# A change to a kernel

A Trainium2 kernel in raw Bass. Each change is traced through the code before it is run; then its result is given, and at the end why.

## The inputs

From the reference program:

~~~python
kernel_name = 'mk_gnn_ffn_d1_gnn_r8_481e9d'
~~~

The reference program's inputs, by name, type and shape:

~~~text
x: float32 [12500, 256]
src: int32 [200000]
dst: int32 [200000]
edge_weight: float32 [200000]
L0_gnn_W1: float32 [256, 256]
L0_gnn_b1: float32 [256]
L0_gnn_W2: float32 [256, 256]
L0_gnn_b2: float32 [256]
L0_ffn_W1: float32 [256, 1024]
L0_ffn_b1: float32 [1024]
L0_ffn_Wg: float32 [1024, 8]
L0_ffn_bg: float32 [8]
L0_ffn_Wd: float32 [8, 1024, 256]
L0_ffn_bd: float32 [8, 256]
~~~

## The kernel

This version passes the check below. Parts that the changes do not touch are left out, as marked.

~~~python
import concourse.bass as bass
from concourse import mybir
from contextlib import ExitStack
P = 128
def bass_gnn_then_routed_ffn(
    nc: bass.Bass,
    x: bass.AP,
    src: bass.AP,
    dst: bass.AP,
    edge_weight: bass.AP,
    gnn_W1: bass.AP,
    gnn_b1: bass.AP,
    gnn_W2: bass.AP,
    gnn_b2: bass.AP,
    ffn_W1: bass.AP,
    ffn_b1: bass.AP,
    ffn_Wg: bass.AP,
    ffn_bg: bass.AP,
    ffn_Wd: bass.AP,
    ffn_bd: bass.AP,
    out: bass.AP,
):
    f32, i32 = mybir.dt.float32, mybir.dt.int32
    ALU, ACT, AX = mybir.AluOpType, mybir.ActivationFunctionType, mybir.AxisListType
    N, C = x.shape
    E = dst.shape[0]
    HID = ffn_W1.shape[1]
    NX = ffn_Wg.shape[1]
    KC = C // P
    KH = HID // P
    T = 4
    GE = T * P
    W = 96
    SLOTS = 8
    HALF = SLOTS // 2
    ITERS = -(-E // (GE * SLOTS))
    NG = ITERS * SLOTS
    NH = NG // HALF
    NB = -(-N // P)
    LAST = N - (NB - 1) * P
    NPAD = NB * P
    DEPTH = 3
    AGG = NPAD + W
    GCH = -(-NG // P)
    TBL = NG + 8
    FULL_ROWS = E // GE
    LAST_EDGES = E - FULL_ROWS * GE
    BODY = (GCH - 1) * P
    TAILG = NG - BODY
    NT = NB + NX - 1
    REG = NPAD + NX * P
    QB = 4
    PAY = HID + C
    FAR = float(1 << 22)
    EPS = 1e-5
    KWIN = (N - 1) // W
    LNC = NB // T
    LNI = LNC // SLOTS
    LTAIL = NB - LNC * T
    assert NX * REG < (1 << 22) and NT * P <= REG and 0 < TAILG <= 32 and FULL_ROWS > BODY
    assert LNC == LNI * SLOTS and LTAIL == 2 and NT % QB == 1 and NB % 2 == 0 and NH < P
    xn_d = nc.dram_tensor("xn_scratch", [N, C], f32, kind="Internal").ap()
    h1_d = nc.dram_tensor("h1_scratch", [NPAD, C], f32, kind="Internal").ap()
    pay_d = nc.dram_tensor("pay_scratch", [NPAD, PAY], f32, kind="Internal").ap()
    list_d = nc.dram_tensor("list_scratch", [NX * REG, 2], i32, kind="Internal").ap()
    gtab_d = nc.dram_tensor("group_scratch", [2, GCH * P], i32, kind="Internal").ap()
    ctx = ExitStack()
    with ctx:
        def sb(name, shape, dt=f32):
            return ctx.enter_context(nc.sbuf_tensor(name, shape, dt))
        def ps(name, shape):
            return ctx.enter_context(nc.psum_tensor(name, shape, f32))
        def sem(name):
            return ctx.enter_context(nc.semaphore(name))
        aggT = sb("aggT", [P, KC, AGG])
# ... lines 76 to 80 left out
        S = sb("S", [P, 2, T, W])
# ... lines 82 to 87 left out
        w1 = sb("w1", [P, KC, HID])
        wgate = sb("wgate", [P, KH, NX])
        b1col = sb("b1col", [P, KH])
        brow = sb("brow", [1, 2 * C + NX])
        ident = sb("ident", [P, P])
        ones = sb("ones", [P, P])
        before = sb("before", [P, P])
# ... lines 95 to 100 left out
        zeros = sb("zeros", [P, KC, P])
# ... lines 102 to 105 left out
        HT = work[:, 0:HID].rearrange("p (k n) -> p k n", k=KH)
        hid = work[:, HID:2 * HID].rearrange("p (k n) -> p k n", k=KH)
        payh = work[:, 2 * HID:3 * HID]
        w0 = 3 * HID
        xnT = work[:, w0:w0 + C].rearrange("p (k n) -> p k n", k=KC)
        xn2, x1, xb = (work[:, w0 + C * n:w0 + C * (n + 1)] for n in (1, 2, 3))
        helu, hout = payh[:, 0:C], payh[:, C:2 * C]
        eneg = sb("eneg", [P, C])
        esum = sb("esum", [P, C])
        bstat = sb("bstat", [P, 6])
        bmv = sb("bmv", [P, 2])
        bstd = sb("bstd", [P, 2])
        LG = sb("LG", [P, NB + DEPTH, NX])
        epsc = sb("epsc", [P, 1])
# ... lines 120 to 129 left out
        RW = GCH * GE
        def table(n, dt=f32):
            v = flat[:, n * RW:(n + 1) * RW]
            return (v if dt is f32 else v.bitcast(dt)).rearrange("p (c e) -> p c e", c=GCH)
        rdst_i, rsrc_i, rwgt, rdst, rsrc, rrel = table(0, i32), table(1, i32), table(2), table(3), table(4), table(5)
        def gvec(n, dt=f32):
            v = flat[:, 6 * RW + n * GCH:6 * RW + (n + 1) * GCH]
            return v if dt is f32 else v.bitcast(dt)
        def grow(n, dt=f32):
            v = work[0:1, n * GCH * P:(n + 1) * GCH * P]
            return v if dt is f32 else v.bitcast(dt)
        rflat = rows[:, :, :, :].rearrange("p s t c -> p (s t c)")
        def gate(n):
            return rflat[:, n * NB * NX:(n + 1) * NB * NX].rearrange("p (b e) -> p b e", e=NX)
        def per_node(n):
            return rflat[:, 7 * NB * NX + n * NB:7 * NB * NX + (n + 1) * NB]
# ... lines 146 to 151 left out
        HTx = work[:, 0:2 * HID].rearrange("p (b k n) -> p b k n", b=2, k=KH)
        assert o2 + QB * C + QB * PAY <= KC * AGG and 6 * RW + 8 * GCH <= KC * AGG
        assert 8 * GCH * P <= 16 * C and 7 * NB * NX + 12 * NB <= SLOTS * T * C
        pA = ps("pA", [P, 2, 512])
        pZ = ps("pZ", [P, 512])
        pT = ps("pT", [P, 512])
        pB = ps("pB", [P, 1024])
        pC = ps("pC", [P, 1024])
        pOV = pZ[:, C:C + KC * W]
        pLG = pT[:, C:C + NX]
        block = ctx.enter_context(nc.Block())
        s_held = {e.engine: sem(f"held_{n}") for n, e in
                  (("sync", nc.sync), ("pool", nc.gpsimd), ("dve", nc.vector), ("act", nc.scalar))}
        s_const = sem("constants_ready")
        NCONST = 12
        s_rows_clear = sem("edge_rows_padded")
# ... lines 168 to 188 left out
        s_blkclear = sem("aggT_block_cleared")
# ... lines 190 to 197 left out
        s_ovc = [sem(f"overflow_window_moved_{l}") for l in range(2)]
        s_stage = [sem(f"block_staged_{l}") for l in range(2)]
        s_z = [sem(f"Z_ready_{l}") for l in range(2)]
        s_zexp = [sem(f"Z_exp_ready_{l}") for l in range(2)]
        s_zneg = [sem(f"Z_negative_part_{l}") for l in range(2)]
        s_elu = [sem(f"elu_ready_{l}") for l in range(2)]
        s_free = [sem(f"elu_store_done_{l}") for l in range(2)]
        s_eln = [sem(f"elu_step_{l}") for l in range(2)]
        s_h1st = sem("h1_stored")
        s_x1st = sem("x1_stored")
        s_xb = sem("x_block_loaded")
        s_tick = sem("dve_tick_step")
        s_var2 = sem("block_variance_ready")
        s_std2 = sem("block_std_ready")
        s_xn2 = sem("block_normalised")
        s_xT = sem("block_transposed")
        s_xTc = sem("block_transpose_copied")
        s_hT = sem("hidden_ready")
        s_hb = sem("hidden_biased")
        s_gelu = sem("hidden_activated")
        s_log = sem("logits_ready")
        s_lg = sem("logits_copied")
        s_hback = sem("hidden_transposed_back")
        s_payc = sem("hidden_rows_copied")
        s_payst = sem("hidden_rows_stored")
        s_payfree = sem("hidden_rows_store_done")
# ... lines 224 to 242 left out
        def need(eng, semaphore, value):
            if isinstance(value, int) and value < 1:
                return
            eng.wait_ge(semaphore, value)
        def hold(eng, semaphore, value):
            if isinstance(value, int) and value < 1:
                return
            eng.wait_ge(semaphore, value)
            if not isinstance(value, int):
                eng.sem_inc(s_held[eng.engine], 1)
        class Steps:
            def __init__(self, eng, semaphore):
                self.eng, self.sem, self.base, self.n = eng, semaphore, 0, 0
            def then(self, ins, own=False):
                self.n += 1
                ins.then_inc(self.sem, 1)
                (hold if own else need)(self.eng, self.sem, self.base + self.n)
        def within(value, low, high):
            return nc.s_assert_within(value, low, high, skip_runtime_bounds_check_because=
                                      "windows end at the group's largest dst, which is below the number of nodes")
        def runs(eng, count):
            yield 0
            with eng.Fori(1, count - 1) as i:
                yield i
            yield count - 1
        def ticks(eng, h, tick):
            g = HALF * h + HALF - 2
            start = eng.value_load(regs[0:1, bass.ds(g, 1), 3], min_val=0, max_val=NB)
            end = eng.value_load(regs[0:1, bass.ds(g + 1, 1), 3], min_val=0, max_val=NB)
            with eng.If(start < end):
                with eng.Fori(start, end) as j:
                    tick(nc.s_assert_within(j, 0, NB - 1, skip_runtime_bounds_check_because=
                                            "the table's last end is the number of blocks"))
        @block.sync
        def _(sp):
            def x_chunk(c):
                return x[bass.ds(c * (T * P), T * P), :].rearrange("(t p) f -> p t f", p=P)
            def xn_chunk(c):
                return xn_d[bass.ds(c * (T * P), T * P), :].rearrange("(t p) f -> p t f", p=P)
            AHEAD = SLOTS - 2
# ... lines 283 to 294 left out
            for i in runs(sp, LNI):
                for s in range(SLOTS):
                    c = SLOTS * i + s
                    to = (s + AHEAD) % SLOTS
                    if not isinstance(i, int) or c + AHEAD <= LNC:
                        need(sp, s_xst[to], 16 * (i + 1 if s >= 2 else i))
                        if isinstance(i, int) and c + AHEAD == LNC:
                            sp.dma_start(rows[:, to, 0, :], x[LNC * T * P:(NB - 1) * P, :]).then_inc(s_xin[to], 16)
                            sp.dma_start(rows[0:LAST, to, 1, :], x[(NB - 1) * P:N, :]).then_inc(s_xin[to], 16)
                        else:
                            sp.dma_start(rows[:, to, :, :], x_chunk(c + AHEAD)).then_inc(s_xin[to], 16)
# ... lines 306 to 311 left out
            sp.dma_start(xn_d[LNC * T * P:(NB - 1) * P, :], rows[:, 0, 0, :]).then_inc(s_xst[0], 16)
            sp.dma_start(xn_d[(NB - 1) * P:N, :], rows[0:LAST, 0, 1, :]).then_inc(s_xst[0], 16)
            for to, frm in ((wg1, gnn_W1), (wg2, gnn_W2), (w1, ffn_W1), (wgate, ffn_Wg)):
                sp.dma_start(to[:, :, :], frm.rearrange("(k p) n -> p k n", p=P)).then_inc(s_w, 16)
            for at, frm in ((0, gnn_b1), (C, gnn_b2), (2 * C, ffn_bg)):
                sp.dma_start(brow[0:1, at:at + frm.shape[0]], frm.rearrange("(a n) -> a n", a=1)).then_inc(s_w, 16)
            with nc.allow_non_contiguous_dma(reason="1024 bias values, once"):
                sp.dma_start(b1col[:, :], ffn_b1.rearrange("(k p) -> p k", p=P)).then_inc(s_w, 16)
            sp.wait_ge(s_const, NCONST)
            for e in range(NX):
                sp.dma_start(list_d[e * REG:(e + 1) * REG, :].rearrange("(p n) a -> p n a", p=P), fill[:, :, :])\
                  .then_inc(s_fill, 16)
            sp.sem_inc(s_free[0], 1)
            with sp.Fori(0, NB) as b:
                sp.wait_ge(s_elu[0], b + 2)
                sp.dma_start(h1_d[bass.ds(b * P, P), :], hout).then_inc(s_h1st, 16)
                sp.wait_ge(s_h1st, 16 * (b + 1))
                sp.sem_inc(s_free[0], 1)
            sp.sem_inc(s_free[1], 1)
            sp.sem_inc(s_payfree, 1)
            sp.wait_ge(s_elu[1], 1)
            sp.dma_start(xb, x[0:P, :]).then_inc(s_xb, 16)
            def hidden_rows(b):
                sp.wait_ge(s_payc, b + DEPTH + 2)
                sp.dma_start(pay_d[bass.ds(b * P, P), 0:HID], payh).then_inc(s_payst, 16)
                sp.wait_ge(s_payst, 16 * (b + 1))
                sp.sem_inc(s_payfree, 1)
            def x1_rows(b, nxt):
                sp.wait_ge(s_elu[1], b + 2)
                sp.dma_start(pay_d[bass.ds(b * P, P), HID:PAY], x1).then_inc(s_x1st, 16)
                if nxt:
                    nxt()
                sp.wait_ge(s_x1st, 16 * (b + 1))
                sp.sem_inc(s_free[1], 1)
            def load_x(b):
                sp.dma_start(xb, x[bass.ds(b * P, P), :]).then_inc(s_xb, 16)
            for b in range(DEPTH):
                x1_rows(b, lambda: load_x(b + 1))
                sp.wait_ge(s_payc, b + 2)
                sp.sem_inc(s_payfree, 1)
            with sp.Fori(DEPTH, NB - 2) as b:
                x1_rows(b, lambda: load_x(b + 1))
                hidden_rows(b - DEPTH)
            x1_rows(NB - 2, lambda: sp.dma_start(xb[0:LAST, :], x[(NB - 1) * P:N, :]).then_inc(s_xb, 16))
            hidden_rows(NB - 2 - DEPTH)
            x1_rows(NB - 1, None)
            for b in range(NB - 1 - DEPTH, NB):
                hidden_rows(b)
            sp.wait_ge(s_stage[1], NB + 1)
            for k in range(KH):
                sp.dma_start(wdk[:, k, :].rearrange("p (x c) -> p x c", x=NX),
                             ffn_Wd[:, k * P:(k + 1) * P, :].rearrange("x p c -> p x c")).then_inc(s_wd, 16)
            sp.dma_start(bd, ffn_bd.rearrange("x (a c) -> a (x c)", a=1)).then_inc(s_wd, 16)
            def load_ids(t, q):
                at = sp.value_load(etab[0:1, 1, bass.ds(t, 1)], min_val=0, max_val=NX * REG - P)
                sp.dma_start(ids[:, q, :], list_d[bass.ds(at, P), :]).then_inc(s_ids[q], 16)
# ... lines 368 to 382 left out
        def _(pool):
# ... lines 384 to 394 left out
            for to, pattern, base, per_lane in ((iota_w, [[1, W]], 0, 0), (woff, [[W, KWIN + 1]], 0, 0),
                                                (prefer, [[-1, NX]], NX, 0), (first, [[REG, NX]], 0, 0),
                                                (tnum, [[1, NT]], 0, 0), (node, [[P, NB]], 0, 1)):
                pool.iota(to[:, :], pattern, base=base, channel_multiplier=per_lane,
                          allow_small_or_imprecise_dtypes=True).then_inc(s_const, 1)
            pool.memset(fill[:, :, 0], N).then_inc(s_const, 1)
            pool.memset(fill[:, :, 1], 0).then_inc(s_const, 1)
            pool.memset(zeros[:, :, :], 0.0).then_inc(s_const, 1)
            pool.wait_ge(s_gvec, 1)
            with nc.allow_non_contiguous_dma(reason="512 values each, once"):
# ... lines 405 to 409 left out
            for i in runs(pool, LNI):
                for s in range(SLOTS):
                    c = SLOTS * i + s
                    hold(pool, s_nmr, c + 1)
                    pool.tensor_scalar(rows[:, s, T - 1, :], rows[:, s, T - 1, :], mv[:, s % 2, T - 1, 0:1],
                                       rstd[:, s % 2, T - 1:T], ALU.subtract, ALU.mult).then_inc(s_np, 1)
                if isinstance(i, int) and i == 0:
                    pool.wait_ge(s_tcopied, 3 * GCH)
                    pool.memset(aggT[:, 0, :], 0.0).then_inc(s_aggclear, 1)
                if isinstance(i, int) and i == LNI - 1:
                    pool.memset(aggT[:, 1, :], 0.0).then_inc(s_aggclear, 1)
            for layer, source in ((0, xn_d), (1, h1_d)):
                if layer == 0:
# ... lines 423 to 437 left out
            with pool.Fori(0, NB // 2) as i:
                for b2 in range(2):
                    hold(pool, s_place, 2 * i + b2 + 1)
                    pool.indirect_dma_start(list_d, bass.IndirectOffsetOnAxis(pstage[:, b2:b2 + 1], 0),
                                            nstage[:, b2, :], None,
                                            bounds_check=NX * REG - 1, oob_is_err=False).then_inc(s_list[b2], 16)
            pool.wait_ge(s_payst, 16 * NB)
            pool.wait_ge(s_x1st, 16 * NB)
            pool.wait_ge(s_stage[1], NB + 1)
            def gather(i, q):
                hold(pool, s_ids[q], 16 * (i + 1))
                pool.indirect_dma_start(payx[:, q, :], None, pay_d,
                                        bass.IndirectOffsetOnAxis(ids[:, q, 0:1], 0)).then_inc(s_pg[q], 16)
            def scatter(t, q):
                hold(pool, s_o, t + 3)
                pool.indirect_dma_start(out, bass.IndirectOffsetOnAxis(ids[:, q, 0:1], 0), obuf[:, q, :],
                                        None, bounds_check=N - 1, oob_is_err=False).then_inc(s_out[q], 16)
            LEAD = QB - 1
            for q in range(LEAD):
# ... lines 457 to 466 left out
        def _(act):
            for n in range(3 * GCH):
# ... lines 469 to 471 left out
                act.activation((tdst, tsrc, twgt)[n // GCH][:, :, c * P:c * P + cnt],
                               pB[:, (n % 2) * 512:(n % 2 + 1) * 512].rearrange("p (t g) -> p t g", t=T)[:, :, 0:cnt],
                               ACT.Copy).then_inc(s_tcopied, 1)
            def root(c, par, n):
                act.wait_ge(s_var, c + 1)
                act.activation(std[:, par, 0:n], mv[:, par, 0:n, 1], ACT.Sqrt, bias=epsc[:, :]).then_inc(s_std, 1)
            def normalise(c, slot, par, n):
                act.wait_ge(s_nmr, c + 1)
                for t in range(1, max(n - 1, 2)):
                    last = act.activation(rows[:, slot, t, :], rows[:, slot, t, :], ACT.Identity,
                                          bias=nmr[:, par, t:t + 1], scale=rstd[:, par, t:t + 1])
                last.then_inc(s_na, 1)
# ... lines 484 to 494 left out
            act.wait_ge(s_const, NCONST)
            def stage_block(layer, j, h):
                act.wait_ge(s_add[layer], HALF * (h + 1) + 2)
                hold(act, s_z[layer], j + 1)
                act.activation(stage[:, :, :], aggT[:, :, bass.ds(j * P, P)], ACT.Copy).then_inc(s_stage[layer], 1)
            def exponent(layer, j):
                act.wait_ge(s_z[layer], j + 2)
                act.wait_ge(s_elu[layer], j + 1)
                act.activation(zneg[:, :], pZ[:, 0:C], ACT.Relu, scale=-1.0).then_inc(s_zneg[layer], 1)
                act.wait_ge(s_zneg[layer], j + 1)
                act.activation(zexp[:, :], zneg[:, :], ACT.Exp, scale=-1.0).then_inc(s_zexp[layer], 1)
            def tick1(j, h):
                stage_block(0, j, h)
                hold(act, s_stage[0], j + 2)
                act.activation(aggT[:, :, bass.ds(j * P, P)], zeros[:, :, :], ACT.Copy).then_inc(s_blkclear, 1)
                exponent(0, j)
            def tick2(j, h, real=True):
                act.wait_ge(s_var2, j + 1)
                act.wait_ge(s_xn2, j + 1)
                act.activation(bstd[:, 0:1], bmv[:, 1:2], ACT.Sqrt, bias=epsc[:, :]).then_inc(s_std2, 1)
                if real:
                    stage_block(1, j, h)
                act.wait_ge(s_hb, j + 1)
                act.wait_ge(s_hback, j + 1)
                act.activation(HT, hid, ACT.Gelu).then_inc(s_gelu, 1)
                if real:
                    exponent(1, j)
                act.wait_ge(s_hback, j + 2)
                act.wait_ge(s_payfree, j + 1)
                act.activation(payh, pC[:, :], ACT.Copy).then_inc(s_payc, 1)
            for sm in (s_stage[0], s_zexp[0], s_stage[1], s_zexp[1], s_std2, s_gelu, s_payc):
                act.sem_inc(sm, 1)
            for layer in range(2):
                def stage_idx(g, s):
                    act.activation(idx[:, s, :], tsrc[:, :, bass.ds(g, 1)].rearrange("p t g -> p (t g)"),
                                   ACT.Copy).then_inc(s_idx[layer], 1)
                if layer:
                    for s in range(SLOTS):
# ... lines 533 to 535 left out
                for i in runs(act, ITERS):
                    for s in range(SLOTS):
                        if not isinstance(i, int) or i < ITERS - 1:
                            hold(act, s_gath[layer][s], 16 * T * (i + 1))
                            stage_idx(SLOTS * i + SLOTS + s, s)
                        if s % HALF == HALF - 1:
                            h = 2 * i + s // HALF
                            ticks(act, h, lambda j: (tick1, tick2)[layer](j, h))
            for j in range(NB, NB + DEPTH):
                tick2(j, None, real=False)
            act.wait_ge(s_dlog, 1)
            act.activation(gate(1), gate(0), ACT.Exp).then_inc(s_gexp, 1)
            def copy_half(t, b2):
                act.wait_ge(s_eT, t + 1)
                act.wait_ge(s_y, t + 1)
                act.activation(HTx[:, b2, 0:KH // 2, :],
                               (pB, pC)[b2][:, 0:512].rearrange("p (k n) -> p k n", k=KH // 2),
                               ACT.Copy).then_inc(s_eTa, 1)
            with act.Fori(0, NT // 2) as i:
                for b2 in range(2):
# ... lines 556 to 558 left out
        def _(dve):
# ... lines 560 to 567 left out
            LO, HI, D, Q = gvec(0), gvec(1), gvec(2), gvec(3)
# ... lines 569 to 587 left out
            def statistics(c, slot, par, n):
                for t in range(n):
                    last = v.bn_stats(stats[:, par, t, :], rows[:, slot, t, :])
                lnc.then(last, own=True)
                for t in range(n):
                    last = v.bn_aggr(mv[:, par, t, :], stats[:, par, t, :])
                last.then_inc(s_var, 1)
            def scales(c, slot, par, n):
                dve.wait_ge(s_std, c + 1)
                lnc.then(v.reciprocal(rstd[:, par, 0:n], std[:, par, 0:n]))
                v.scalar_tensor_tensor(out=nmr[:, par, 0:n], in0=mv[:, par, 0:n, 0], scalar=-1.0,
                                       in1=rstd[:, par, 0:n], op0=ALU.mult, op1=ALU.mult).then_inc(s_nmr, 1)
                v.tensor_scalar(rows[:, slot, 0, :], rows[:, slot, 0, :], mv[:, par, 0, 0:1], rstd[:, par, 0:1],
                                ALU.subtract, ALU.mult).then_inc(s_nd, 1)
            for i in runs(dve, LNI):
                first_chunk = isinstance(i, int) and i == 0
# ... lines 604 to 636 left out
            tc.then(v.tensor_copy(R[:, 0:NH], A[:, 1:NH + 1]))
            tc.then(v.tensor_scalar(R[:, 0:NH], R[:, 0:NH], 7, None, ALU.arith_shift_right))
            ends = regs[0:1, :, 3].rearrange("o (h g) -> o h g", g=HALF)
            tc.then(v.tensor_copy(ends[:, :, HALF - 1], R[:, 0:NH]))
            tc.then(v.tensor_copy(ends[:, 1:NH, HALF - 2], R[:, 0:NH - 1]))
            tc.then(v.memset(work[:, :], 0.0))
            v.memset(bmv[:, :], 1.0).then_inc(s_regs, 1)
            for sm in (s_xn2, s_hb, s_elu[0], s_elu[1], s_var2, s_xTc, s_lg):
                dve.sem_inc(sm, 1)
            dve.sem_inc(s_o, 2)
            dve.wait_ge(s_const, NCONST)
            dve.wait_ge(s_tcopied, 3 * GCH)
            dve.wait_ge(s_tbl_clear, 3)
            dve.wait_ge(s_regs, 1)
            dve.wait_ge(s_aggclear, 2)
            def build_S(layer, g, half):
                dve.wait_ge(s_mm[layer], g + (SLOTS - 1))
                for t in range(T):
                    last = v.tensor_scalar(S[:, half, t, :], iota_w[:, :], tdst[:, t, bass.ds(g, 1)],
                                           twgt[:, t, bass.ds(g, 1)], ALU.is_equal, ALU.mult)
                last.then_inc(s_S[layer], 1)
            def add_group(layer, g, half):
                ws = dve.value_load(regs[0:1, bass.ds(g, 1), 0], min_val=0, max_val=NG * P)
                we = dve.value_load(regs[0:1, bass.ds(g, 1), 1], min_val=0, max_val=NG * P)
                base = dve.value_load(regs[0:1, bass.ds(g, 1), 2], min_val=0, max_val=N - 1)
                hold(dve, s_add[layer], g + 2)
                with dve.If(ws < we):
                    with dve.Fori(ws, we) as w:
                        k = within(w - ws + 1, 1, KWIN)
                        v.tensor_scalar(cur[:, :], tdst[:, :, bass.ds(g, 1)].rearrange("p t g -> p (t g)"),
                                        woff[:, bass.ds(k, 1)], None, ALU.subtract).then_inc(s_ovc[layer], 1)
                        dve.wait_ge(s_ovc[layer], w + 1)
                        for t in range(T):
                            last = v.tensor_scalar(Sov[:, t, :], iota_w[:, :], cur[:, t:t + 1],
                                                   twgt[:, t, bass.ds(g, 1)], ALU.is_equal, ALU.mult)
                        last.then_inc(s_ovS[layer], 1)
                        dve.wait_ge(s_ovmm[layer], w + 1)
                        at = within(base + k * W, 0, N - 1)
                        far = aggT[:, :, bass.ds(at, W)]
                        v.tensor_tensor(far, far, pOV.rearrange("p (k n) -> p k n", k=KC), ALU.add)\
                         .then_inc(s_ovadd[layer], 1)
                        hold(dve, s_ovadd[layer], w + 1)
                dve.wait_ge(s_mm[layer], g + 1 + SLOTS)
                to = aggT[:, :, bass.ds(base, W)]
                v.tensor_tensor(to, to, pA[:, half, 0:KC * W].rearrange("p (k n) -> p k n", k=KC), ALU.add)\
                 .then_inc(s_add[layer], 1)
            def elu(layer, j, to):
                dve.wait_ge(s_zexp[layer], j + 2)
                v.tensor_scalar(eneg[:, :], zexp[:, :], -1.0, None, ALU.add).then_inc(s_eln[layer], 1)
                dve.wait_ge(s_free[layer], j + 1)
                dve.wait_ge(s_eln[layer], j + 1)
                return v.scalar_tensor_tensor(out=to, in0=pZ[:, 0:C], scalar=0.0, in1=eneg[:, :],
                                              op0=ALU.max, op1=ALU.add)
            def tick1(j):
                elu(0, j, hout).then_inc(s_elu[0], 1)
            bc = Steps(dve, s_tick)
            def tick2(j, real=True):
                bc.base, bc.n = 3 * j if real else 2 * NB + j, 0
                dve.wait_ge(s_std2, j + 2)
                bc.then(v.reciprocal(bstd[:, 1:2], bstd[:, 0:1]))
                dve.wait_ge(s_xT, j + 1)
                v.tensor_scalar(xn2, x1, bmv[:, 0:1], bstd[:, 1:2], ALU.subtract, ALU.mult).then_inc(s_xn2, 1)
                if real:
                    bc.then(elu(1, j, esum[:, :]))
                    dve.wait_ge(s_xb, 16 * (j + 1))
                    v.tensor_tensor(x1, esum[:, :], xb, ALU.add).then_inc(s_elu[1], 1)
                    dve.wait_ge(s_elu[1], j + 2)
                    bc.then(v.bn_stats(bstat[:, :], x1), own=True)
                    v.bn_aggr(bmv[:, :], bstat[:, :]).then_inc(s_var2, 1)
                dve.wait_ge(s_hT, j + 2)
                dve.wait_ge(s_gelu, j + 2)
                v.tensor_tensor(hid, pB[:, :].rearrange("p (k n) -> p k n", k=KH),
                                b1col[:, :].unsqueeze(2).to_broadcast([P, KH, P]), ALU.add).then_inc(s_hb, 1)
                dve.wait_ge(s_xT, j + 2)
                v.tensor_copy(xnT, pT[:, 0:C].rearrange("p (k n) -> p k n", k=KC)).then_inc(s_xTc, 1)
                dve.wait_ge(s_log, j + 2)
                v.tensor_copy(LG[:, bass.ds(j, 1), :].rearrange("p b e -> p (b e)"), pLG).then_inc(s_lg, 1)
            for layer in range(2):
                if layer:
                    dve.wait_ge(s_blkclear, NB)
                    dve.wait_ge(s_w, 8 * 16)
                dve.sem_inc(s_add[layer], 2)
                build_S(layer, 0, 0)
                with dve.Fori(0, ITERS) as i:
                    for s in range(SLOTS):
                        g = SLOTS * i + s
                        build_S(layer, g + 1, (s + 1) % 2)
                        add_group(layer, g, s % 2)
                        if s % HALF == HALF - 1:
                            ticks(dve, 2 * i + s // HALF, (tick1, tick2)[layer])
            for j in range(NB, NB + DEPTH):
                if j > NB:
                    dve.sem_inc(s_var2, 1)
                tick2(j, real=False)
            gc = Steps(dve, s_gate)
            dve.wait_ge(s_lg, NB + DEPTH + 1)
            dve.wait_ge(s_mm[1], NG + SLOTS)
            lg = LG[:, DEPTH:DEPTH + NB, :]
            DL, EX, SC, OH, CNT, INC, PL = (gate(n) for n in range(7))
            MX, EM, SM, RS, GATE, SMX, VAL, AT, FARV, PLACE = (per_node(n) for n in range(10))
            def wide(a):
                return a.unsqueeze(2).to_broadcast([P, NB, NX])
            def across(a):
                return a.unsqueeze(1).to_broadcast([P, NB, NX])
            gc.then(v.tensor_reduce(MX, lg, axis=AX.X, op=ALU.max))
            v.tensor_tensor(DL, lg, wide(MX), ALU.subtract).then_inc(s_dlog, 1)
            gc.then(v.tensor_scalar(VAL, node[:, :], float(N), None, ALU.is_lt))
            gc.then(v.tensor_scalar(FARV, VAL, -FAR, FAR, ALU.mult, ALU.add))
# ... lines 745 to 749 left out
            gc.then(v.tensor_tensor(SC, SC, wide(SMX), ALU.is_equal))
            v.tensor_tensor(OH, SC, wide(VAL), ALU.mult).then_inc(s_oh, 1)
            gc.then(v.tensor_reduce(SM, EX, axis=AX.X, op=ALU.add))
            gc.then(v.reciprocal(RS, SM))
            gc.then(v.tensor_tensor(GATE, EM, RS, ALU.mult))
            dve.wait_ge(s_rank, 1)
            HB = NB // 2
# ... lines 757 to 771 left out
            def stage_places(b, b2):
                v.tensor_copy(pstage[:, b2:b2 + 1], PLACE[:, bass.ds(b, 1)])
                v.tensor_copy(nstage[:, b2, 0:1], node[:, bass.ds(b, 1)])
                v.tensor_copy(nstage[:, b2, 1:2].bitcast(f32), GATE[:, bass.ds(b, 1)]).then_inc(s_place, 1)
# ... lines 776 to 805 left out
            def copy_half(t, b2):
                dve.wait_ge(s_eT, t + 1)
                v.tensor_copy(HTx[:, b2, KH // 2:KH, :],
                              (pB, pC)[b2][:, 512:1024].rearrange("p (k n) -> p k n", k=KH // 2)).then_inc(s_eTd, 1)
            def output(t, q, need_out):
                dve.wait_ge(s_y, t + 3)
                need_out()
                v.scalar_tensor_tensor(out=obuf[:, q, :], in0=pA[:, q % 2, 0:C], scalar=ids[:, q, 1:2].bitcast(f32),
                                       in1=payx[:, q, HID:PAY], op0=ALU.mult, op1=ALU.add).then_inc(s_o, 1)
            copy_half(0, 0)
            for q in range(QB):
                copy_half(q + 1, (q + 1) % 2)
                output(q, q, lambda: None)
            with dve.Fori(1, NT // QB) as i:
                for q in range(QB):
                    t = QB * i + q
                    copy_half(t + 1, (q + 1) % 2)
                    output(t, q, lambda: dve.wait_ge(s_out[q], 16 * i))
            output(NT - 1, 0, lambda: dve.wait_ge(s_out[0], 16 * (NT // QB)))
        @block.tensor
        def _(pe):
# ... lines 827 to 847 left out
            def products(slot, Sx, to, semaphore):
                for k in range(KC):
                    for t in range(T):
                        last = mm(to[:, k * W:(k + 1) * W], rows[:, slot, t, k * P:(k + 1) * P], Sx[:, t, :],
                                  start=(t == 0), stop=(t == T - 1))
                last.then_inc(semaphore, 1)
            def z_part(layer, j):
                wg, bat = ((wg1, 0), (wg2, C))[layer]
                pe.wait_ge(s_stage[layer], j + 2)
                pe.wait_ge(s_elu[layer], j + 1)
                mm(pZ[:, 0:C], ones[0:1, :], brow[0:1, bat:bat + C], start=True, stop=False)
                for k in range(KC):
                    last = mm(pZ[:, 0:C], stage[:, k, :], wg[:, k, :], start=False, stop=(k == KC - 1))
                last.then_inc(s_z[layer], 1)
            def tick1(j):
                z_part(0, j)
            def tick2(j, real=True):
                pe.wait_ge(s_xTc, j + 1)
                pe.wait_ge(s_hb, j + 1)
                for m in range(KH):
                    for k in range(KC):
                        last = mm(pB[:, m * P:(m + 1) * P], w1[:, k, m * P:(m + 1) * P], xnT[:, k, :],
                                  start=(k == 0), stop=(k == KC - 1))
                last.then_inc(s_hT, 1)
                pe.wait_ge(s_xn2, j + 2)
                for k in range(KC):
                    last = nc.tensor.transpose(pT[:, k * P:(k + 1) * P], xn2[:, k * P:(k + 1) * P], ident[:, :])
                last.then_inc(s_xT, 1)
                if real:
                    z_part(1, j)
                pe.wait_ge(s_gelu, j + 2)
                pe.wait_ge(s_xTc, j + 2)
                pe.wait_ge(s_lg, j + 1)
                mm(pLG, ones[0:1, :], brow[0:1, 2 * C:2 * C + NX], start=True, stop=False)
                for m in range(KH):
                    last = mm(pLG, HT[:, m, :], wgate[:, m, :], start=False, stop=(m == KH - 1))
                last.then_inc(s_log, 1)
                pe.wait_ge(s_payc, j + 1)
                for m in range(KH):
                    last = nc.tensor.transpose(pC[:, m * P:(m + 1) * P], HT[:, m, :], ident[:, :])
                last.then_inc(s_hback, 1)
            pe.wait_ge(s_w, 8 * 16)
            for layer in range(2):
                pe.sem_inc(s_mm[layer], SLOTS)
                with pe.Fori(0, ITERS) as i:
                    for s in range(SLOTS):
                        g = SLOTS * i + s
# ... lines 895 to 901 left out
                        pe.wait_ge(s_S[layer], g + 1)
                        pe.wait_ge(s_add[layer], g + 1)
                        products(s, S[:, s % 2, :, :], pA[:, s % 2, :], s_mm[layer])
                        if s % HALF == HALF - 1:
                            ticks(pe, 2 * i + s // HALF, (tick1, tick2)[layer])
            for j in range(NB, NB + DEPTH):
                tick2(j, real=False)
            pe.wait_ge(s_oh, 1)
            pe.wait_ge(s_payc, NB + DEPTH + 1)
            pe.wait_ge(s_hb, NB + DEPTH + 1)
            HB = NB // 2
            for to, what in ((pB, before), (pC, ones)):
                for n in range(2):
                    last = mm(to[:, n * 512:n * 512 + HB * NX], what[:, :],
                              gate(3)[:, n * HB:(n + 1) * HB, :].rearrange("p b e -> p (b e)"), start=True, stop=True)
            last.then_inc(s_rank, 1)
            pe.wait_ge(s_wd, 16 * (KH + 1))
            pe.wait_ge(s_etr, 1)
            def transpose_tile(i, q):
                pe.wait_ge(s_pg[q], 16 * (i + 1))
                for m in range(KH):
                    last = nc.tensor.transpose((pB, pC)[q % 2][:, m * P:(m + 1) * P],
                                               payx[:, q, m * P:(m + 1) * P], ident[:, :])
                last.then_inc(s_eT, 1)
            def expert(t, q):
                ec = pe.value_load(etab[0:1, 0, bass.ds(t, 1)], min_val=0, max_val=(NX - 1) * C)
                pe.wait_ge(s_o, t + 1)
                mm(pA[:, q % 2, 0:C], ones[0:1, :], bd[0:1, bass.ds(ec, C)], start=True, stop=False)
                pe.wait_ge(s_eTa, t + 1)
                pe.wait_ge(s_eTd, t + 1)
                for m in range(KH):
                    last = mm(pA[:, q % 2, 0:C], HTx[:, q % 2, m, :], wdk[:, m, bass.ds(ec, C)],
                              start=False, stop=(m == KH - 1))
                last.then_inc(s_y, 1)
# ... lines 936 to 941 left out
_INS = ['x', 'src', 'dst', 'edge_weight', 'L0_gnn_W1', 'L0_gnn_b1', 'L0_gnn_W2', 'L0_gnn_b2',
        'L0_ffn_W1', 'L0_ffn_b1', 'L0_ffn_Wg', 'L0_ffn_bg', 'L0_ffn_Wd', 'L0_ffn_bd']
def kernel(**inputs):
# ... lines 945 to 950 left out
    for name in _INS:
        a = _np.ascontiguousarray(inputs[name])
        arrays[f"in_{name}_dram"] = a
        args.append(nc.dram_tensor(f"in_{name}_dram", a.shape, _mybir.dt.from_np(a.dtype), kind="ExternalInput").ap())
    args.append(nc.dram_tensor("out_0_dram", inputs['x'].shape, _mybir.dt.float32, kind="ExternalOutput").ap())
# ... lines 956 to 960 left out
~~~

## The check

Each version is built for the chip and then run in the instruction-level simulator with its race detector on. The run must end, and the outputs must be finite and agree with the reference within bounds. A version can fail by a data race, a semaphore race, a deadlock, NaN or inf, wrong values, a read of memory that it has not written, or a refusal by the build. The simulator fills memory that was never written with NaN and refuses most reads of bytes that still belong to an earlier tile.

## Change 1, to the kernel above

~~~diff
--- before.py
+++ after.py
@@ -39,7 +39,7 @@
     NB = -(-N // P)
     LAST = N - (NB - 1) * P
     NPAD = NB * P
-    DEPTH = 3
+    DEPTH = 5
     AGG = NPAD + W
     GCH = -(-NG // P)
     TBL = NG + 8
@@ -158,7 +158,7 @@
         pB = ps("pB", [P, 1024])
         pC = ps("pC", [P, 1024])
         pOV = pZ[:, C:C + KC * W]
-        pLG = pT[:, C:C + NX]
+        pLG = pA[:, 1, KC * W:KC * W + NX]
         block = ctx.enter_context(nc.Block())
         s_held = {e.engine: sem(f"held_{n}") for n, e in
                   (("sync", nc.sync), ("pool", nc.gpsimd), ("dve", nc.vector), ("act", nc.scalar))}
@@ -203,6 +203,7 @@
         s_elu = [sem(f"elu_ready_{l}") for l in range(2)]
         s_free = [sem(f"elu_store_done_{l}") for l in range(2)]
         s_eln = [sem(f"elu_step_{l}") for l in range(2)]
+        s_zused = sem("Z_used_2")
         s_h1st = sem("h1_stored")
         s_x1st = sem("x1_stored")
         s_xb = sem("x_block_loaded")
@@ -265,6 +266,8 @@
             with eng.Fori(1, count - 1) as i:
                 yield i
             yield count - 1
+        def flows(k, j):
+            return not isinstance(j, int) or j - k < NB
         def ticks(eng, h, tick):
             g = HALF * h + HALF - 2
             start = eng.value_load(regs[0:1, bass.ds(g, 1), 3], min_val=0, max_val=NB)
@@ -322,8 +325,10 @@
                 sp.dma_start(list_d[e * REG:(e + 1) * REG, :].rearrange("(p n) a -> p n a", p=P), fill[:, :, :])\
                   .then_inc(s_fill, 16)
             sp.sem_inc(s_free[0], 1)
+            sp.wait_ge(s_elu[0], 2)
+            sp.sem_inc(s_free[0], 1)
             with sp.Fori(0, NB) as b:
-                sp.wait_ge(s_elu[0], b + 2)
+                sp.wait_ge(s_elu[0], b + 3)
                 sp.dma_start(h1_d[bass.ds(b * P, P), :], hout).then_inc(s_h1st, 16)
                 sp.wait_ge(s_h1st, 16 * (b + 1))
                 sp.sem_inc(s_free[0], 1)
@@ -331,32 +336,30 @@
             sp.sem_inc(s_payfree, 1)
             sp.wait_ge(s_elu[1], 1)
             sp.dma_start(xb, x[0:P, :]).then_inc(s_xb, 16)
-            def hidden_rows(b):
-                sp.wait_ge(s_payc, b + DEPTH + 2)
-                sp.dma_start(pay_d[bass.ds(b * P, P), 0:HID], payh).then_inc(s_payst, 16)
-                sp.wait_ge(s_payst, 16 * (b + 1))
+            def blocks_io(j, load=None, x1_rows=True, hidden_rows=True):
+                if x1_rows or load is not None:
+                    sp.wait_ge(s_elu[1], j + 2)
+                if load is not None:
+                    load()
+                if x1_rows:
+                    sp.dma_start(pay_d[bass.ds((j - 1) * P, P), HID:PAY], x1).then_inc(s_x1st, 16)
+                    sp.wait_ge(s_x1st, 16 * j)
+                sp.sem_inc(s_free[1], 1)
+                sp.wait_ge(s_payc, j + 2)
+                if hidden_rows:
+                    b = j - DEPTH
+                    sp.dma_start(pay_d[bass.ds(b * P, P), 0:HID], payh).then_inc(s_payst, 16)
+                    sp.wait_ge(s_payst, 16 * (b + 1))
                 sp.sem_inc(s_payfree, 1)
-            def x1_rows(b, nxt):
-                sp.wait_ge(s_elu[1], b + 2)
-                sp.dma_start(pay_d[bass.ds(b * P, P), HID:PAY], x1).then_inc(s_x1st, 16)
-                if nxt:
-                    nxt()
-                sp.wait_ge(s_x1st, 16 * (b + 1))
-                sp.sem_inc(s_free[1], 1)
-            def load_x(b):
-                sp.dma_start(xb, x[bass.ds(b * P, P), :]).then_inc(s_xb, 16)
-            for b in range(DEPTH):
-                x1_rows(b, lambda: load_x(b + 1))
-                sp.wait_ge(s_payc, b + 2)
-                sp.sem_inc(s_payfree, 1)
-            with sp.Fori(DEPTH, NB - 2) as b:
-                x1_rows(b, lambda: load_x(b + 1))
-                hidden_rows(b - DEPTH)
-            x1_rows(NB - 2, lambda: sp.dma_start(xb[0:LAST, :], x[(NB - 1) * P:N, :]).then_inc(s_xb, 16))
-            hidden_rows(NB - 2 - DEPTH)
-            x1_rows(NB - 1, None)
-            for b in range(NB - 1 - DEPTH, NB):
-                hidden_rows(b)
+            def load_x(j):
+                sp.dma_start(xb, x[bass.ds(j * P, P), :]).then_inc(s_xb, 16)
+            for j in range(DEPTH):
+                blocks_io(j, lambda: load_x(j), x1_rows=j > 0, hidden_rows=False)
+            with sp.Fori(DEPTH, NB - 1) as j:
+                blocks_io(j, lambda: load_x(j))
+            blocks_io(NB - 1, lambda: sp.dma_start(xb[0:LAST, :], x[(NB - 1) * P:N, :]).then_inc(s_xb, 16))
+            for j in range(NB, NB + DEPTH):
+                blocks_io(j, x1_rows=j == NB)
             sp.wait_ge(s_stage[1], NB + 1)
             for k in range(KH):
                 sp.dma_start(wdk[:, k, :].rearrange("p (x c) -> p x c", x=NX),
@@ -498,30 +501,34 @@
                 hold(act, s_z[layer], j + 1)
                 act.activation(stage[:, :, :], aggT[:, :, bass.ds(j * P, P)], ACT.Copy).then_inc(s_stage[layer], 1)
             def exponent(layer, j):
-                act.wait_ge(s_z[layer], j + 2)
+                act.wait_ge(s_z[layer], j + 1)
                 act.wait_ge(s_elu[layer], j + 1)
                 act.activation(zneg[:, :], pZ[:, 0:C], ACT.Relu, scale=-1.0).then_inc(s_zneg[layer], 1)
                 act.wait_ge(s_zneg[layer], j + 1)
                 act.activation(zexp[:, :], zneg[:, :], ACT.Exp, scale=-1.0).then_inc(s_zexp[layer], 1)
             def tick1(j, h):
-                stage_block(0, j, h)
-                hold(act, s_stage[0], j + 2)
-                act.activation(aggT[:, :, bass.ds(j * P, P)], zeros[:, :, :], ACT.Copy).then_inc(s_blkclear, 1)
+                if flows(0, j):
+                    stage_block(0, j, h)
                 exponent(0, j)
-            def tick2(j, h, real=True):
-                act.wait_ge(s_var2, j + 1)
-                act.wait_ge(s_xn2, j + 1)
-                act.activation(bstd[:, 0:1], bmv[:, 1:2], ACT.Sqrt, bias=epsc[:, :]).then_inc(s_std2, 1)
-                if real:
+                if flows(0, j):
+                    hold(act, s_stage[0], j + 2)
+                    act.activation(aggT[:, :, bass.ds(j * P, P)], zeros[:, :, :], ACT.Copy).then_inc(s_blkclear, 1)
+            def tick2(j, h):
+                if flows(0, j):
                     stage_block(1, j, h)
-                act.wait_ge(s_hb, j + 1)
-                act.wait_ge(s_hback, j + 1)
-                act.activation(HT, hid, ACT.Gelu).then_inc(s_gelu, 1)
-                if real:
+                if flows(1, j):
                     exponent(1, j)
+                if flows(2, j):
+                    act.wait_ge(s_var2, j + 1)
+                    act.wait_ge(s_xn2, j + 1)
+                    act.activation(bstd[:, 0:1], bmv[:, 1:2], ACT.Sqrt, bias=epsc[:, :]).then_inc(s_std2, 1)
                 act.wait_ge(s_hback, j + 2)
                 act.wait_ge(s_payfree, j + 1)
                 act.activation(payh, pC[:, :], ACT.Copy).then_inc(s_payc, 1)
+                if flows(4, j):
+                    act.wait_ge(s_hb, j + 2)
+                    act.wait_ge(s_log, j + 2)
+                    act.activation(HT, hid, ACT.Gelu).then_inc(s_gelu, 1)
             for sm in (s_stage[0], s_zexp[0], s_stage[1], s_zexp[1], s_std2, s_gelu, s_payc):
                 act.sem_inc(sm, 1)
             for layer in range(2):
@@ -541,8 +548,10 @@
                         if s % HALF == HALF - 1:
                             h = 2 * i + s // HALF
                             ticks(act, h, lambda j: (tick1, tick2)[layer](j, h))
+                if layer == 0:
+                    tick1(NB, None)
             for j in range(NB, NB + DEPTH):
-                tick2(j, None, real=False)
+                tick2(j, None)
             act.wait_ge(s_dlog, 1)
             act.activation(gate(1), gate(0), ACT.Exp).then_inc(s_gexp, 1)
             def copy_half(t, b2):
@@ -640,8 +649,10 @@
             tc.then(v.tensor_copy(ends[:, :, HALF - 1], R[:, 0:NH]))
             tc.then(v.tensor_copy(ends[:, 1:NH, HALF - 2], R[:, 0:NH - 1]))
             tc.then(v.memset(work[:, :], 0.0))
+            tc.then(v.memset(pZ[:, 0:C], 0.0))
+            tc.then(v.memset(pT[:, 0:C], 0.0))
             v.memset(bmv[:, :], 1.0).then_inc(s_regs, 1)
-            for sm in (s_xn2, s_hb, s_elu[0], s_elu[1], s_var2, s_xTc, s_lg):
+            for sm in (s_zused, s_xn2, s_hb, s_elu[0], s_elu[1], s_var2, s_xTc, s_lg):
                 dve.sem_inc(sm, 1)
             dve.sem_inc(s_o, 2)
             dve.wait_ge(s_const, NCONST)
@@ -683,32 +694,41 @@
             def elu(layer, j, to):
                 dve.wait_ge(s_zexp[layer], j + 2)
                 v.tensor_scalar(eneg[:, :], zexp[:, :], -1.0, None, ALU.add).then_inc(s_eln[layer], 1)
-                dve.wait_ge(s_free[layer], j + 1)
+                if layer == 0:
+                    dve.wait_ge(s_free[0], j + 1)
                 dve.wait_ge(s_eln[layer], j + 1)
                 return v.scalar_tensor_tensor(out=to, in0=pZ[:, 0:C], scalar=0.0, in1=eneg[:, :],
                                               op0=ALU.max, op1=ALU.add)
             def tick1(j):
                 elu(0, j, hout).then_inc(s_elu[0], 1)
             bc = Steps(dve, s_tick)
-            def tick2(j, real=True):
-                bc.base, bc.n = 3 * j if real else 2 * NB + j, 0
-                dve.wait_ge(s_std2, j + 2)
-                bc.then(v.reciprocal(bstd[:, 1:2], bstd[:, 0:1]))
-                dve.wait_ge(s_xT, j + 1)
-                v.tensor_scalar(xn2, x1, bmv[:, 0:1], bstd[:, 1:2], ALU.subtract, ALU.mult).then_inc(s_xn2, 1)
-                if real:
-                    bc.then(elu(1, j, esum[:, :]))
+            def tick2(j):
+                bc.base, bc.n = 2 * j, 0
+                if flows(3, j):
+                    dve.wait_ge(s_xT, j + 1)
+                    dve.wait_ge(s_hT, j + 1)
+                    v.tensor_copy(xnT, pT[:, 0:C].rearrange("p (k n) -> p k n", k=KC)).then_inc(s_xTc, 1)
+                if flows(4, j):
+                    dve.wait_ge(s_gelu, j + 1)
+                    v.tensor_tensor(hid, pB[:, :].rearrange("p (k n) -> p k n", k=KH),
+                                    b1col[:, :].unsqueeze(2).to_broadcast([P, KH, P]), ALU.add).then_inc(s_hb, 1)
+                if flows(1, j):
+                    hsum = elu(1, j, esum[:, :])
+                    hsum.then_inc(s_zused, 1)
+                if flows(2, j):
+                    dve.wait_ge(s_std2, j + 2)
+                    bc.then(v.reciprocal(bstd[:, 1:2], bstd[:, 0:1]))
+                    dve.wait_ge(s_xT, j + 1)
+                    v.tensor_scalar(xn2, x1, bmv[:, 0:1], bstd[:, 1:2], ALU.subtract, ALU.mult).then_inc(s_xn2, 1)
+                if flows(1, j):
                     dve.wait_ge(s_xb, 16 * (j + 1))
+                    dve.wait_ge(s_free[1], j + 1)
+                    dve.wait_ge(s_zused, j + 2)
+                    dve.wait_ge(s_xn2, j + 2)
                     v.tensor_tensor(x1, esum[:, :], xb, ALU.add).then_inc(s_elu[1], 1)
                     dve.wait_ge(s_elu[1], j + 2)
                     bc.then(v.bn_stats(bstat[:, :], x1), own=True)
                     v.bn_aggr(bmv[:, :], bstat[:, :]).then_inc(s_var2, 1)
-                dve.wait_ge(s_hT, j + 2)
-                dve.wait_ge(s_gelu, j + 2)
-                v.tensor_tensor(hid, pB[:, :].rearrange("p (k n) -> p k n", k=KH),
-                                b1col[:, :].unsqueeze(2).to_broadcast([P, KH, P]), ALU.add).then_inc(s_hb, 1)
-                dve.wait_ge(s_xT, j + 2)
-                v.tensor_copy(xnT, pT[:, 0:C].rearrange("p (k n) -> p k n", k=KC)).then_inc(s_xTc, 1)
                 dve.wait_ge(s_log, j + 2)
                 v.tensor_copy(LG[:, bass.ds(j, 1), :].rearrange("p b e -> p (b e)"), pLG).then_inc(s_lg, 1)
             for layer in range(2):
@@ -724,10 +744,10 @@
                         add_group(layer, g, s % 2)
                         if s % HALF == HALF - 1:
                             ticks(dve, 2 * i + s // HALF, (tick1, tick2)[layer])
+                if layer == 0:
+                    tick1(NB)
             for j in range(NB, NB + DEPTH):
-                if j > NB:
-                    dve.sem_inc(s_var2, 1)
-                tick2(j, real=False)
+                tick2(j)
             gc = Steps(dve, s_gate)
             dve.wait_ge(s_lg, NB + DEPTH + 1)
             dve.wait_ge(s_mm[1], NG + SLOTS)
@@ -854,38 +874,41 @@
             def z_part(layer, j):
                 wg, bat = ((wg1, 0), (wg2, C))[layer]
                 pe.wait_ge(s_stage[layer], j + 2)
-                pe.wait_ge(s_elu[layer], j + 1)
+                pe.wait_ge((s_elu[0], s_zused)[layer], j + 2)
                 mm(pZ[:, 0:C], ones[0:1, :], brow[0:1, bat:bat + C], start=True, stop=False)
                 for k in range(KC):
                     last = mm(pZ[:, 0:C], stage[:, k, :], wg[:, k, :], start=False, stop=(k == KC - 1))
                 last.then_inc(s_z[layer], 1)
             def tick1(j):
                 z_part(0, j)
-            def tick2(j, real=True):
-                pe.wait_ge(s_xTc, j + 1)
-                pe.wait_ge(s_hb, j + 1)
+            def tick2(j):
+                if flows(4, j - 1):
+                    pe.wait_ge(s_gelu, j + 1)
+                pe.wait_ge(s_payc, j + 1)
                 for m in range(KH):
-                    for k in range(KC):
-                        last = mm(pB[:, m * P:(m + 1) * P], w1[:, k, m * P:(m + 1) * P], xnT[:, k, :],
-                                  start=(k == 0), stop=(k == KC - 1))
-                last.then_inc(s_hT, 1)
-                pe.wait_ge(s_xn2, j + 2)
-                for k in range(KC):
-                    last = nc.tensor.transpose(pT[:, k * P:(k + 1) * P], xn2[:, k * P:(k + 1) * P], ident[:, :])
-                last.then_inc(s_xT, 1)
-                if real:
-                    z_part(1, j)
-                pe.wait_ge(s_gelu, j + 2)
-                pe.wait_ge(s_xTc, j + 2)
+                    last = nc.tensor.transpose(pC[:, m * P:(m + 1) * P], HT[:, m, :], ident[:, :])
+                last.then_inc(s_hback, 1)
+                if flows(3, j):
+                    pe.wait_ge(s_xTc, j + 2)
                 pe.wait_ge(s_lg, j + 1)
                 mm(pLG, ones[0:1, :], brow[0:1, 2 * C:2 * C + NX], start=True, stop=False)
                 for m in range(KH):
                     last = mm(pLG, HT[:, m, :], wgate[:, m, :], start=False, stop=(m == KH - 1))
                 last.then_inc(s_log, 1)
-                pe.wait_ge(s_payc, j + 1)
-                for m in range(KH):
-                    last = nc.tensor.transpose(pC[:, m * P:(m + 1) * P], HT[:, m, :], ident[:, :])
-                last.then_inc(s_hback, 1)
+                if flows(3, j):
+                    pe.wait_ge(s_hb, j + 2)
+                    for m in range(KH):
+                        for k in range(KC):
+                            last = mm(pB[:, m * P:(m + 1) * P], w1[:, k, m * P:(m + 1) * P], xnT[:, k, :],
+                                      start=(k == 0), stop=(k == KC - 1))
+                    last.then_inc(s_hT, 1)
+                if flows(0, j):
+                    z_part(1, j)
+                if flows(2, j):
+                    pe.wait_ge(s_xn2, j + 2)
+                    for k in range(KC):
+                        last = nc.tensor.transpose(pT[:, k * P:(k + 1) * P], xn2[:, k * P:(k + 1) * P], ident[:, :])
+                    last.then_inc(s_xT, 1)
             pe.wait_ge(s_w, 8 * 16)
             for layer in range(2):
                 pe.sem_inc(s_mm[layer], SLOTS)
@@ -905,10 +928,10 @@
                         if s % HALF == HALF - 1:
                             ticks(pe, 2 * i + s // HALF, (tick1, tick2)[layer])
             for j in range(NB, NB + DEPTH):
-                tick2(j, real=False)
+                tick2(j)
             pe.wait_ge(s_oh, 1)
             pe.wait_ge(s_payc, NB + DEPTH + 1)
-            pe.wait_ge(s_hb, NB + DEPTH + 1)
+            pe.wait_ge(s_hb, NB + 5)
             HB = NB // 2
             for to, what in ((pB, before), (pC, ones)):
                 for n in range(2):
~~~

### Trace

1. Hunks in order.
- `DEPTH` goes 3 to 5; `LG` grows by two blocks.
- `pLG` moves from `pT` to `pA[:, 1, KC*W:...]`, the bank of odd groups' products.
- `s_zused` and `flows(k, j)` (true while j-k < NB) are added.
- SP: `s_free[0]` gets an extra step, the h1 store waits `b + 3`, and `blocks_io` replaces `x1_rows`/`hidden_rows`.
- ACT: `exponent` waits `s_z >= j+1`; `tick1`/`tick2` are reordered; `tick1(NB)` is added.
- DVE: memsets of `pZ` and `pT`, `s_zused` preset, `tick2` reordered with `flows`, `tick1(NB)` added.
- PE: `z_part` waits `s_elu[0]` or `s_zused >= j+2`; `tick2` is reordered; the final wait is `s_hb >= NB+5`.

2. Presets. ACT and DVE preset their semaphores by 1 in printed lines. Those of PE (`s_z`, `s_xT`, `s_hT`, `s_log`, `s_hback`) sit in left-out lines; the old waits such as `s_xT >= j+1` at j=0 fit only a preset of 1.

3. Layer 0. At tick 0 ACT reads the zeroed `pZ` after `s_elu[0] >= 1`. DVE writes `hout` and `s_elu[0]` becomes 2. PE `z_part(0,0)` waits for 2 and writes `pZ`. Tick 1 emits block 0 with `s_elu[0]` = 3, which SP b=0 awaits. DVE tick 1 needs `s_free[0] >= 2`, given by the added increment; tick 2 needs 3, given after store 0. `tick1(NB)` brings `s_elu[0]` to NB+2, the wait of b=NB-1. This closes without deadlock.

4. Layer 1 depth. Block b goes: stage and z at tick b, `x1` at b+1, `xn2` and its transpose at b+2, `xnT` and `s_hT` at b+3, `hid` and Gelu at b+4, logits and `pC` at b+5. `LG[:, DEPTH:...]` with 5 matches, and `b = j - DEPTH` matches in `blocks_io`.

5. SP counts. `xb` has one initial load and then one per tick 0..NB-1, so NB+1 loads. DVE tick NB waits `16*(NB+1)`. The `x1` store at tick j waits `16*j`, first 16 at j=1, last 16*NB. `s_free[1]` is j+1 before tick j. `s_payc` is j+2 after tick j, and hidden rows run b=0..NB-1. These agree.

6. Does `pLG` in bank 1 of `pA` meet `add_group`? A tick follows s=3 or 7, whose products use half 1. PE writes `pLG` after `s_xTc >= j+2`, which DVE raises after its add of that group. VectorE is strict FIFO, by the Trainium skill on PSUM. The next product write into half 1 needs `s_S` from `build_S(g+2)`, issued after the `LG` copy. In the epilogue `s_lg >= j+1` orders the pair. This closes.

7. Does `pOV` disturb z, now held in the same bank between ticks? A first matmul clears written-bits over the bank and not data, as the skill's PSUM page states, and z's accumulation has ended by then. ACT reads `pZ` after `stage_block` has waited for the half's adds, and later overflow matmuls need `s_ovS`, raised after `elu`. This closes. `x1`, `bmv`, `bstd` and `esum` reuse is covered by `s_xn2 >= j+2`, `s_std2 >= j+2`, `s_free[1] >= j+1` (SP's store of `x1`), ACT's `s_xn2 >= j+1` (`bstd`), and `exponent`'s `s_elu[1] >= j+1`.

8. Steps: ticks 0..NB make two increments each, giving 2NB+2; tick NB+1 has base 2NB+2 and makes one. `s_var2` ends at NB+2, as ACT's std at NB+1 needs. `s_hb` gets 1+NB+4 = NB+5, the final wait. `s_gelu` also reaches NB+5, the wait of PE tick NB+4. The counts close.

9. First reads: `work`, `pZ` and `pT` are zeroed. `pB` at tick 0 holds leftovers of the table transposes, read by DVE after `s_tcopied >= 3*GCH`; how much they wrote is in left-out lines. Whether left-out PE lines used `pT` or `pZ` beside the new memsets cannot be settled either.

10. Who orders `pB` between PE and DVE? PE: `pe.wait_ge(s_hb, j + 2)`, then the w1 matmuls, then `s_hT`. DVE reads `pB` under `flows(4, j)`, guarded itself only by `dve.wait_ge(s_gelu, j + 1)`. The wait `dve.wait_ge(s_hT, j + 1)` stands in the preceding `flows(3, j)` block. In the steady state both run: at tick j, `s_hT >= j+1` covers the write of tick j-1. Is there a tick with flows(4) but not flows(3)? Yes, j = NB+3: flows(3) asks NB < NB, false; flows(4) asks NB-1 < NB, true.

11. Follow that tick. PE tick NB+2 has flows(3) true: it writes `pLG`, raises `s_log` to NB+4, waits `s_hb >= NB+4`, then writes `pB` and raises `s_hT` to NB+4. This is the last block's hidden layer. DVE tick NB+2 raises `s_xTc` and `s_hb` to NB+4, skips flows(1) and flows(2), waits `s_log >= NB+4` and copies `LG`. DVE tick NB+3 skips the `s_hT` wait, waits `s_gelu >= NB+4`, and reads all of `pB`.

12. Does `s_gelu >= NB+4` carry the missing order? ACT's Gelu of tick NB+2 waits `s_hback >= NB+4`, `s_hb >= NB+4` and `s_log >= NB+4`. PE raises both `s_hback` and `s_log` in tick NB+2 before the `pB` matmuls. So the Gelu and the matmuls both start from `s_hb`, and neither waits for the other. SP's `s_payfree` comes from `s_payc`, also before. No path leads from `s_hT = NB+4` to the DVE read.

13. The read of `pB` at NB+3 is therefore unordered with the PE writes into the same two banks. The missing edge exists on every schedule; whether values also go wrong depends on whether Gelu outlasts the matmuls. Earlier phases show no certain fault. The likely result is a race report on `pB` in the epilogue, between the hidden-layer matmuls and the bias addition.

Verdict before the run: it fails with a data race (chance of passing: 5 in 100).

### Result

The version failed with a data race.

~~~text
PsumBankConflict: PSUM bank conflict (core 0): DVE READ(pB) and the earlier PE WRITE(pB) both use PSUM bank 4, partitions 0-31, and nothing orders them: the earlier instruction is PE instruction #10433 and engine DVE is only synchronized with PE instructions through #10425.
Prior Instruction I-7189 :  PE Matmult out=[dt.float32@pB_set+384:[[1024, 128], [1, 128]]] in=[dt.float32@work_set+3200:[[4096, 128], [1, 128]], dt.float32@w1_set+1408:[[2048, 128], [1, 128]]] start_tensor_calc=False stop_tensor_calc=True tile_size=(128, 128) tile_position=(0, 0) 
Current Instruction I-5360 : DVE TensorTensor wait:S[hidden_activated]>=102 out=[dt.float32@work_set+1024:[[4096, 128], [1, 1024]]] in=[dt.float32@pB_set:[[1024, 128], [1, 1024]], dt.float32@b1col_set:[[8, 128], [1, 8], [0, 128]]] op=AluOpType.add  update:S[hidden_biased]++1
~~~

## Trying a fix

Steps 10 to 13 found this: `hidden_activated>=102` is NB+4, with NB = 98. PE `#10425` is the last logits matmul; `#10433`, eight later, is m=3, k=1, the final write to bank 4. The bias addition needs its own `s_hT` wait under `flows(4, j)`; the `xnT` copy keeps its.

~~~diff
--- before.py
+++ after.py
@@ -710,4 +710,5 @@
                     v.tensor_copy(xnT, pT[:, 0:C].rearrange("p (k n) -> p k n", k=KC)).then_inc(s_xTc, 1)
                 if flows(4, j):
+                    dve.wait_ge(s_hT, j + 1)
                     dve.wait_ge(s_gelu, j + 1)
                     v.tensor_tensor(hid, pB[:, :].rearrange("p (k n) -> p k n", k=KH),
~~~

At tick NB+3 the new wait asks for NB+4, which PE raises after its last hidden-layer matmul; that PE tick needs only `s_hb` from DVE tick NB+2, so no cycle arises. Earlier ticks already satisfy it. The other `flows` guards close in the epilogue. What remains is wrong values at the end or a later conflict in left-out lines; both look unlikely. Chance of passing: 88 in 100.

The patched version passed the check.

The pass confirms that the added wait orders the bias addition after the hidden-layer matmuls; it does not show correctness on a chip, where the patched version was not run. The patch cures the fault: the edge binds only at tick NB+3 and gives up only the unordered overlap there. In the forecast, "needs only `s_hb` from DVE tick NB+2" is false: `pe.wait_ge(s_xTc, j + 2)` needs that tick too. No circular wait follows.

## Why change 1 failed

A tick that skips a wait loses the order that this wait alone gave; here its other waits and the waits of earlier ticks did not cover the `pB` matmuls of PE tick NB+2. The kernel before the change had an unconditional `dve.wait_ge(s_hT, j + 2)` before this read; the change left the wait inside the shorter-lived `flows(3, j)` block.

The Trainium skill on PSUM says that overlapping accesses by two engines to one bank and quadrant raise a collision error, with wrong reads. A chip is exposed too; not run.

The trace in hindsight. The forecast was right, by the reported cause. Step 10 decided it by finding the tick where the later guard holds and the earlier one does not; step 12 then showed that `s_gelu` carries no order for the matmuls. Both steps hold. Steps 2 and 9 rested on left-out lines: PE's presets, and earlier use of `pB`, `pT` and `pZ`. The patched version, which differs from the failing one by the added wait alone, met no fault at these places in the check. Step 7 passes over tick NB, where `exponent` runs with `stage_block` skipped; whether an earlier tick's wait for the adds covers the last groups there rests on left-out lines, and the check reported no fault. The trace named no second fault, and the run showed none.

To carry over. When a software pipeline gives each stage its own drain condition, look at every tick where a later stage runs and the earlier one has stopped. List the waits that the later stage was inheriting from the earlier stage's block.
